# A change to a kernel

A Trainium2 kernel in Tile for eight cores. Each change is traced through the code before it is run; then its result is given, and at the end why.

## The inputs

From the reference program:

~~~python
kernel_name = 'mk_macaron_d1_jaxref_r8_800db0'
~~~

The reference program's inputs, by name, type and shape, before any split over the cores:

~~~text
L0_attn_x: bfloat16 [1, 2048, 128]
L0_attn_Wq: bfloat16 [128, 128]
L0_attn_Wk: bfloat16 [128, 128]
L0_attn_Wv: bfloat16 [128, 128]
L0_attn_Wo: bfloat16 [128, 128]
L0_attn_gn_weight: bfloat16 [128]
L0_attn_gn_bias: bfloat16 [128]
L0_ffn_Wqkv: bfloat16 [6, 128, 3072]
L0_ffn_q_scale: bfloat16 [6, 64]
L0_ffn_k_scale: bfloat16 [6, 64]
L0_ffn_Wo: bfloat16 [6, 1024, 128]
L0_ffn_ln_g: bfloat16 [6, 128]
L0_ffn_ln_b: bfloat16 [6, 128]
L0_ffn_W1: bfloat16 [6, 128, 682]
L0_ffn_b1: bfloat16 [6, 682]
L0_ffn_W2: bfloat16 [6, 341, 128]
L0_ffn_b2: bfloat16 [6, 128]
~~~

## The kernel

This version passes the check below. Parts that the changes do not touch are left out, as marked.

~~~python
import math
from contextlib import ExitStack
import ml_dtypes
import numpy as np
import concourse.bass as bass
import concourse.tile as tile
from concourse import mybir
F32 = mybir.dt.float32
BF = mybir.dt.bfloat16
ALU = mybir.AluOpType
ACT = mybir.ActivationFunctionType
AX = mybir.AxisListType
DEP = 6
OWN = 256
TK = 288
TX = 289
LNEXP = "natural_log_exp_and_others"
NEG = -1.0e30
def input_shard_spec():
    return {}
def _consts():
    bf = ml_dtypes.bfloat16
# ... lines 23 to 31 left out
    c = {"tabs": tabs.astype(bf)}
    p = np.arange(128)
    ident = np.eye(128)
    c["ident"] = ident.astype(bf)
    c["identf"] = ident.astype(np.float32)
    c["cm"] = (ident - 1.0 / 128).astype(np.float32)
    c["cmb"] = c["cm"].astype(bf)
    c["mean"] = np.full((128, 128), 1.0 / 128).astype(bf)
    d2 = np.zeros((128, 32))
    for cc in range(32):
        d2[64 * (cc % 2) : 64 * (cc % 2) + 64, cc] = 1
    c["d2"] = d2.astype(bf)
    e2 = np.zeros((128, 2, 128))
    for h in range(4):
        e2[32 * h, h % 2, 0:64] = 1
        e2[32 * h + 1, h % 2, 64:128] = 1
    c["e2"] = e2.astype(bf)
    oh = np.zeros((128, 2, 32))
    eb = np.zeros((128, 2, 2, 128))
    for k in range(2):
        for pp in range(128):
            oh[pp, k, 4 * k + pp // 32] = 1
            for g in range(4):
                eb[32 * g + 4 * k + pp // 32, k, g % 2, pp] = 1
    c["oh"] = oh.astype(bf)
    c["eb"] = eb.astype(bf)
    r = np.arange(32)[:, None]
    j = (np.arange(128) % 64)[None, :]
    mb = np.where((j >= r) & (j <= r + 32), 0.0, NEG)
    c["mb"] = np.tile(mb, (4, 1)).astype(bf)
    ohq = np.tile(np.eye(32), (4, 8))
    c["ohq"] = ohq.astype(bf)
    onesrow = np.zeros((8, 128, 2, 162))
    onesrow[:, ::32] = 1
    onesrow[0, :, 0, 0:33] = 0
    c["onesrow"] = onesrow.astype(bf)
    m0 = np.stack([np.tile(mb, (4, 1))] * 8)
    m0[0, :, 0:32] = NEG
    c["m0"] = m0.astype(bf)
    fl = np.ones((8, 128, 1))
    fl[0] = 0
    c["flag"] = fl.astype(np.float32)
    gam = 1.0 - np.exp(np.linspace(math.log(1 / 32.0), math.log(1 / 512.0), 8))
# ... lines 75 to 97 stand in the diff
    def __init__(self, tc, ins, outs, es, pid, safe):
        self.tc, self.ins, self.outs, self.pid, self.safe = tc, ins, outs, pid, safe
        self.nc = tc.nc
        ep = es.enter_context
        self.cp = ep(tc.tile_pool(name="cp" + "s" * safe, bufs=1))
        self.wp = ep(tc.tile_pool(name="wp" + "s" * safe, bufs=1))
        self.wk = ep(tc.tile_pool(name="wk" + "s" * safe, bufs=1))
        self.w1 = ep(tc.tile_pool(name="w1" + "s" * safe, bufs=1))
        self.st = ep(tc.tile_pool(name="st" + "s" * safe, bufs=1))
        self.w2 = ep(tc.tile_pool(name="w2" + "s" * safe, bufs=2))
        self.pm = ep(tc.tile_pool(name="pm" + "s" * safe, bufs=2, space=bass.MemoryType.PSUM))
        self.psim = ep(tc.tile_pool(name="psim" + "s" * safe, bufs=1, space=bass.MemoryType.PSUM))
        self.pre = self.add1 = self.w2mm = None
        self.gelus = []
    def px(self, s, shape, dt=F32):
        return self.pm.tile(shape, dt, name=f"px{s}", tag=f"px{s}")
    def sb(self, i, shape, dt=F32):
        return self.psim.tile(shape, dt, name=f"S{i}", tag=f"S{i}")
    def load_consts(self):
        nc, cp = self.nc, self.cp
        pid = self.pid
        C = _consts()
        self.c = {}
        ins = self.ins
# ... lines 122 to 124 left out
        ho = ((pid + 7) % 8) * 256 + 223
        nc.sync.dma_start(out=self.xin[0:33, 0, :], in_=xr[bass.ds(ho, 33), :])
        for i in range(2):
            nc.sync.dma_start(out=self.xin[:, 1 + i, :], in_=xr[bass.ds(pid * 256 + 128 * i, 128), :])
        def pack(keys, q, core=False):
            arrs = [C[k] for k in keys]
            if core:
                flat = np.concatenate([a.reshape(8, 128, -1) for a in arrs], 2)
            else:
                flat = np.concatenate([a.reshape(128, -1) for a in arrs], 1)
            dt = F32 if flat.dtype == np.float32 else BF
            d = nc.inline_tensor(flat, name=f"c{int(self.safe)}_{keys[0]}")
            t = cp.tile([128, flat.shape[-1]], dt, name="k_" + keys[0])
            q.dma_start(out=t[:], in_=d[bass.ds(pid, 1)].rearrange("o p f -> (o p) f") if core else d[:])
            o = 0
            for k, a in zip(keys, arrs):
                shp = a.shape[2:] if core else a.shape[1:]
                n = int(np.prod(shp))
                v = t[:, o : o + n]
                if len(shp) > 1:
                    names = "abc"[: len(shp)]
                    v = v.rearrange(f"p ({' '.join(names)}) -> p {' '.join(names)}", **dict(zip(names, shp)))
# ... lines 147 to 154 stand in the diff
        q.dma_start(out=rows[6:12, :], in_=ins["L0_ffn_ln_b"][:, :])
        q.dma_start(out=rows[12:13, :], in_=ins["L0_attn_gn_weight"][:].rearrange("(o f) -> o f", o=1))
        q.dma_start(out=rows[13:14, :], in_=ins["L0_attn_gn_bias"][:].rearrange("(o f) -> o f", o=1))
        qs = self.wk.tile([6, 2, 64], BF, name="qs", tag="U1")
        for k, name in enumerate(("q", "k")):
            q.dma_start(out=qs[:, k, :], in_=ins[f"L0_ffn_{name}_scale"][:, :])
        self.qs = qs
# ... lines 162 to 174 stand in the diff
        for i in range(2):
            q.dma_start(
                out=b1r[0:65:32, i, :, 0:341], in_=ins["L0_ffn_b1"][3 * i : 3 * i + 3, :].rearrange("o (t c) -> o t c", t=2)
            )
            q.dma_start(out=b2r[0:65:32, i, :], in_=ins["L0_ffn_b2"][3 * i : 3 * i + 3, :])
        self.rows, self.b1r, self.b2r = rows, b1r, b2r
        self.eps = cp.tile([128, 1], F32, name="eps")
        nc.vector.memset(self.eps[:], 1e-5)
        self.seen = cp.tile([128, 256], F32, name="seen")
        nc.gpsimd.memset(self.seen[:], 0.0)
        self.ones1 = cp.tile([128, 1], F32, name="ones1")
# ... lines 186 to 188 left out
    def small_params(self):
        nc, cp = self.nc, self.cp
        ps = self.px(0, [128, 64], BF)
        idn = self.c["ident"]
        rep = self.wk.tile([6, 2, 2, 4, 32], BF, name="rep", tag="U0")
        for k in range(2):
            nc.vector.tensor_copy(
                rep[:, k], self.qs[:, k, :].rearrange("l (t d) -> l t d", t=2).unsqueeze(2).to_broadcast([6, 2, 4, 32])
            )
        nc.tensor.transpose(ps[:, 0:14], self.rows[:], idn[0:14, 0:14])
        for i in range(4):
            nc.tensor.transpose(
                ps[:, 20 + 6 * i : 26 + 6 * i], rep[:, i // 2, i % 2].rearrange("l r d -> l (r d)"), idn[0:6, 0:6]
            )
        self.col = cp.tile([128, 44], F32, name="col")
        nc.vector.tensor_copy(self.col[:, 0:14], ps[:, 0:14])
# ... lines 205 to 210 stand in the diff
        W["v"] = self.st.tile([128, 1024], BF, name="wv", tag="wv")
        nc.sync.dma_start(out=W["v"][:], in_=ins["L0_ffn_Wqkv"][l, :, 2048:3072])
        W["o"] = self.st.tile([128, 8, 128], BF, name="wo", tag="wo")
        nc.sync.dma_start(out=W["o"][:], in_=ins["L0_ffn_Wo"][l].rearrange("(c p) f -> p c f", p=128))
        W["qk"] = self.wp.tile([128, 2048], BF, name=f"wqk{l}")
        raw = self.st.tile([128, 2048], BF, name="wqkr", tag="wqkr")
        nc.sync.dma_start(out=raw[:], in_=ins["L0_ffn_Wqkv"][l, :, 0:2048])
        W["raw"] = raw
        if l == 0:
            self.order_qk(0, W)
        W["w1"] = self.wp.tile([128, 2, 342], BF, name=f"w1{l}")
        nc.gpsimd.memset(W["w1"][:, :, 341:342], 0.0)
        nc.sync.dma_start(out=W["w1"][:, :, 0:341], in_=ins["L0_ffn_W1"][l].rearrange("p (t c) -> p t c", t=2))
        W["w2"] = self.wp.tile([114, 3, 128], BF, name=f"w2{l}")
        nc.gpsimd.memset(W["w2"][:, 2, :], 0.0)
        nc.sync.dma_start(out=W["w2"][:, 0:2, :], in_=ins["L0_ffn_W2"][l, 0:228, :].rearrange("(c p) f -> p c f", p=114))
        nc.sync.dma_start(out=W["w2"][0:113, 2, :], in_=ins["L0_ffn_W2"][l, 228:341, :])
        return W
    def order_qk(self, l, W):
        nc = self.nc
        src = W["raw"][:].rearrange("p (a h t d) -> p t a h d", a=8, h=4, t=2)
        dst = W["qk"][:].rearrange("p (a t h d) -> p t a h d", a=8, t=2, h=4)
        for t in range(2):
            i = (nc.gpsimd if l else nc.vector).tensor_copy(dst[:, t], src[:, t])
            if l:
                self.after(i, self.came)
    def tables(self, l, W):
# ... lines 238 to 240 left out
        for k in range(2):
            ca, sb_ = 20 + 12 * k + l, 26 + 12 * k + l
            for i, (tab, col, neg) in enumerate(((0, ca, 1.0), (1, sb_, -1.0), (0, sb_, 1.0), (1, ca, 1.0))):
                j = nc.gpsimd.tensor_scalar(
                    t8[:, k, i % 2, i // 2, :], tabs[:, 2 * k + tab, :], self.col[:, col : col + 1], neg, ALU.mult, ALU.mult
                )
                if l:
                    self.after(j, self.came)
        W["t8"] = t8
    def prep_a(self, l, W, late=None):
        nc = self.nc
        pt = self.px(1, [128, 1024], BF)
# ... lines 253 to 256 left out
        b0 = 32 * (l % 3)
        one = self.c["onesrow"][b0 : b0 + 1, 1, 0:1]
        for u in range(2):
            pl = self.px(u, [128, 342])
            o, br = pl[b0 : b0 + 1, :], self.b1r[b0 : b0 + 1, l // 3, u, :]
            nc.tensor.matmul(
                o, lhsT=self.lnbb[:, l : l + 1], rhs=W["w1"][:, u, :], start=True, stop=False, tile_position=(0, b0),
                skip_group_check=True,
# ... lines 265 to 270 left out
        i = (nc.gpsimd if l else nc.vector).tensor_scalar(W["w1"][:], W["w1"][:], self.col[:, l : l + 1], None, ALU.mult)
        self.after(i, self.came)
        W["vt"] = wvt
    def prep_b(self, l, W, late=None):
        nc = self.nc
        wvt = W["vt"]
        M = self.wp.tile([128, 16, 128], BF, name=f"M{l}")
        for half in range(2):
            for e in range(2):
                pmm = self.px(e, [128, 512])
                for i in range(4):
                    p = 4 * half + i
                    mm = nc.tensor.matmul(
                        pmm[:, 128 * i : 128 * i + 128],
                        lhsT=wvt[64 * e : 64 * e + 64, 128 * p : 128 * p + 128],
                        rhs=W["o"][64 * e : 64 * e + 64, p, :],
                        start=True, stop=True, tile_position=(64 * e, 0),
                    )
                    if self.w2mm is not None:
                        self.after(mm, self.w2mm)
                dst = M[:].rearrange("p (a b) f -> p b a f", b=2)[:, e, 4 * half : 4 * half + 4, :]
                src = pmm[:].rearrange("p (a f) -> p a f", f=128)
                if e and late is None:
                    nc.vector.tensor_copy(dst, src)
                else:
                    i = nc.scalar.activation(dst, src, ACT.Copy)
                    if late is not None:
                        self.after(i, late)
        W["M"] = M
    def lnexp(self):
        if self.pre is not None and not self.gelus:
            return
        i = self.nc.scalar.preload_act_table_set(LNEXP)
        for g in self.gelus:
            self.after(i, g)
        self.pre, self.gelus = i, []
    def after(self, i, j):
        self.tc.add_manual_dep(
            i.ins, j.ins.name, mybir.DependencyInfo(mybir.DependencyClass.NoSync, mybir.DependencyReason.DATA), reason="order"
        )
# ... lines 311 to 313 left out
        )
    def tact(self, *a, **k):
        i = self.nc.scalar.activation(*a, **k)
        if self.pre is not None:
            self.after(i, self.pre)
        return i
    def ln_rstd(self, s, xc, n, rstd):
        nc = self.nc
        sq = self.wk.tile([128, TX], BF, name="lnsq", tag=f"lnsq{s}")
        nc.scalar.activation(sq[:, 0:n], xc[:, 0:n], ACT.Square)
        var = self.px(s, [128, n])
# ... lines 325 to 338 stand in the diff
    def attn(self, W):
        nc, c = self.nc, self.c
        X = self.X
        wq = W["qk"][:].rearrange("p (k g t m) -> p k g t m", k=2, g=4, t=2)
        t8 = W["t8"]
        xs = self.w2.tile([128, TK], BF, name="xs", tag="xs")
        KR = self.wk.tile([128, 2, 4, TK], BF, name="KR", tag="KR")
        d = [dict(), dict()]
        banks = {(0, 1): ("S0", "S1", "S2"), (1, 1): ("S3", "px1"), (1, 0): ("S0", "S1"), (0, 0): ("S2", "S3")}
        def shift(s):
            n, k0 = self.NK[s], self.K0[s]
            nc.vector.tensor_copy(xs[0:64, k0 : k0 + n], X[s][0:64, 2 : 2 + n])
            i = nc.vector.tensor_copy(xs[64:128, k0 : k0 + n], X[s][64:128, 1 : 1 + n])
            if s == 0 and self.add1 is not None:
                self.after(self.add1, i)
        def keysT(s):
            px = self.px(s, [128, 2, 128], BF)
            for i in range(4):
                nc.tensor.transpose(
                    px[64 * (i % 2) : 64 * (i % 2) + 64, i // 2, :], xs[:, 128 * s + 32 * i : 128 * s + 32 * i + 64], c["ident"][:],
                    tile_position=(0, 64 * (i % 2)),
                )
            Xw = self.wk.tile([128, 2, 128], BF, name="Xw", tag=f"Xw{s}")
            d[s]["Xw"] = Xw
            return nc.vector.tensor_copy(Xw[:], px[:])
        def span(s, k):
            return (self.K0[s], self.NK[s]) if k else (32 + 128 * s, 128)
        def proj(s, k):
            p0, n = span(s, k)
            qb = self.wk.tile([128, 8, n], BF, name="qb", tag=f"qb{s}{k}")
            sq = self.wk.tile([128, 8, n], BF, name="sq", tag=f"sq{s}{k}")
            if k:
                d[s]["ss"] = self.px(s, [128, self.NK[s]])
            per = 512 // n
            for b, tag in enumerate(banks[s, k]):
                cs = list(range(per * b, min(8, per * b + per)))
                ps = (self.pm if tag[0] == "p" else self.psim).tile([128, len(cs), n], F32, name=tag, tag=tag)
                for j, cc in enumerate(cs):
                    nc.tensor.matmul(ps[:, j, :], lhsT=wq[:, k, cc % 4, cc // 4], rhs=xs[:, p0 : p0 + n], start=True, stop=True)
                if (s, k, b) in ((0, 1, 1), (0, 0, 1)):
                    nc.vector.tensor_copy(qb[:, cs[0] : cs[-1] + 1, :], ps[:])
                else:
                    nc.scalar.activation(qb[:, cs[0] : cs[-1] + 1, :], ps[:], ACT.Copy)
            d[s]["qb", k], d[s]["sq", k] = qb, sq
        def squares(s, k):
            p0, n = span(s, k)
            qb, sq, ss = d[s]["qb", k], d[s]["sq", k], d[s]["ss"]
            for t in range(2):
                sl = slice(4 * t, 4 * t + 4)
# ... lines 388 to 391 left out
                for g in range(4):
                    o = self.NK[s] - n
                    mm = nc.tensor.matmul(
# ... lines 395 to 399 left out
        def rot(s, k):
            p0, n = span(s, k)
# ... lines 402 to 408 left out
            mb = self.w1.tile([128, 2, 4, n], BF, name="mb", tag=f"mb{s}{k}")
            shp = [128, 2, 4, n]
            nc.vector.tensor_tensor(ma, qb, t8[:, k, 0, :, p0 : p0 + n].unsqueeze(2).to_broadcast(shp), ALU.mult)
            d[s]["mb", k] = nc.vector.tensor_tensor(mb[:], qb[:, ::-1], t8[:, k, 1, :, p0 : p0 + n].unsqueeze(2).to_broadcast(shp), ALU.mult)
# ... lines 413 to 415 left out
            def add():
# ... lines 417 to 435 left out
        def norm(s, k):
            p0, n = span(s, k)
# ... lines 438 to 441 left out
            for j in range(2):
                for b in range(2):
                    r = slice(64 * b, 64 * b + 64)
                    d[s]["pb", k] = nc.tensor.matmul(
                        pb[b][:, j, :], lhsT=c["eb"][r, k, j, :], rhs=rT[r, o : o + n], start=True, stop=True,
                        tile_position=(64 * b, 0),
# ... lines 448 to 467 left out
        def sim(s):
            S = [bank(s, h, [128, 256]) for h in range(4)]
# ... lines 470 to 477 left out
        def sim2(s, wi, behind=None):
            QR, S = d[s]["QR"], d[s]["S"]
            for wi in (wi,):
                for g in range(4):
                    for t in range(2):
                        for par in range(2):
                            i = 2 * wi + par
                            for h in range(4):
# ... lines 486 to 488 left out
                                mm = nc.tensor.matmul(
# ... lines 490 to 496 left out
        def soft(s):
            S = d[s]["S"]
# ... lines 499 to 505 left out
                    den[32 * h : 32 * h + 32, :], lhsT=c["d2"][:], rhs=P[:, h, :], start=True, stop=True, tile_position=(0, 32 * h)
# ... lines 507 to 516 left out
        def spread(s, behind=None):
            rd = d[s]["rd"]
            pd = [bank(s, 1 + i, [128, 2, 256]) for i in range(2)]
            for i in range(2):
                for h2 in range(2):
                    r = slice(64 * h2, 64 * h2 + 64)
                    mm = nc.tensor.matmul(
                        pd[h2][:, i, :], lhsT=c["e2"][r, i, :], rhs=rd[r, :], start=True, stop=True, tile_position=(64 * h2, 0)
# ... lines 525 to 533 left out
        def pv(s):
            P, Xw = d[s]["P"], d[s]["Xw"]
            U = self.wk.tile([128, 4, 4, 4, 32], BF, name="U", tag=f"U{s}")
            for wi in range(2):
                for par in range(2):
                    r = slice(64 * par, 64 * par + 64)
                    pu = bank(s, 3 + 2 * wi + par, [128, 4, 128])
                    d[s]["pv"] = mm = nc.tensor.matmul(
                        pu[:], lhsT=Xw[r, wi, :], rhs=P[r, :, 128 * wi : 128 * wi + 128], start=True, stop=True,
                        tile_position=(64 * par, 0),
# ... lines 544 to 546 left out
                    dst = U[:, 2 * wi + par].rearrange("p h g q -> p h (g q)")
# ... lines 548 to 554 left out
        def mout(s):
            U = d[s]["U"]
            po = bank(s, 7, [128, 4, 32])
            for g in range(4):
                for h in range(4):
                    mm = nc.tensor.matmul(
# ... lines 561 to 583 left out
        add = rot(0, 0)
# ... lines 585 to 587 left out
        self.after(d[1]["n", 0, 0], d[0]["mx"])
        self.after(d[0]["n", 1, 128], d[1]["n", 0, 0])
        self.after(d[0]["mb", 0], d[0]["n", 1, 128])
        add()
        norm(0, 0)
        self.after(d[0]["n", 1, 0], d[0]["n", 0, 0])
# ... lines 594 to 596 left out
        self.after(keysT(1), d[0]["n", 1, 0])
# ... lines 598 to 603 left out
        soft(0)
        pv(1)
        spread(0)
        pnorm(0)
        pv(0)
        mout(1)
        self.recv()
        mout(0)
        self.xcopy = nc.vector.tensor_copy(X[1][:, 0:2], X[0][:, 160:162])
    def recv(self):
        nc = self.nc
# ... lines 615 to 622 stand in the diff
        def head(s):
            n = self.XH[s] + 127
            xs = self.w2.tile([128, n], BF, name="xs2", tag=f"xs2{s}")
            i0 = nc.vector.tensor_copy(xs[0:64, :], X[s][0:64, 1 : 1 + n])
# ... lines 627 to 632 stand in the diff
            d[s + 2] = self.ln_rstd(s, xc, n, rstd)
            xn = self.wk.tile([128, n], BF, name="xn", tag=f"xn{s}")
            nc.vector.tensor_tensor(xn[:], xc[:], rstd[:, 0:n], ALU.mult)
            d[s] = xn
        def up(s):
            n = self.XH[s] + 127
            xn = d[s]
            hh = self.wk.tile([114, 3, n], BF, name="hh", tag=f"hh{s}")
            pp = [None, None]
            for u in (1, 0):
                pp[u] = self.sb(2 * s + u, [114, 3, n])
                for i in range(3):
                    mm = nc.tensor.matmul(
                        pp[u][:, i, :], lhsT=self.b1r[b0 : b0 + 1, l // 3, u, 114 * i : 114 * i + 114],
                        rhs=c["onesrow"][b0 : b0 + 1, s, 0:n], start=(i == 0), stop=False, tile_position=(b0, 0), skip_group_check=True,
                    )
                    self.after(mm, self.xcmm if (s, u) == (0, 1) else self.varmm)
            for u in (1, 0):
                for i in range(3):
                    nc.tensor.matmul(
                        pp[u][:, i, :], lhsT=W["w1"][:, u, 114 * i : 114 * i + 114], rhs=xn[:], start=False, stop=(i == 2),
                        skip_group_check=True,
                    )
            ge = self.wk.tile([114, 3, n], BF, name="ge", tag=f"ge{s}")
            gi = nc.scalar.activation(ge[:], pp[1][:], ACT.Gelu)
            for i in d[2:]:
                self.after(gi, i)
            self.gelus.append(gi)
            nc.vector.tensor_tensor(hh[:], pp[0][:], ge[:], ALU.mult)
            d[s] = hh
        def down(s):
            n = self.XH[s] + 127
            hh = d[s]
            po = self.px(s, [128, n])
            nc.tensor.matmul(
                po[:], lhsT=self.b2r[b0 : b0 + 1, l // 3, :], rhs=c["onesrow"][b0 : b0 + 1, s, 0:n], start=True, stop=False,
                tile_position=(b0, 0), skip_group_check=True,
            )
            for i in range(3):
# ... lines 672 to 777 stand in the diff
                Ws.append(self.load_w(l + 1))
            self.lnexp()
            if first and l == 0:
                self.tables(0, Ws[0])
            self.attn(Ws[l])
            if first and l + 1 < DEP:
                self.order_qk(l + 1, Ws[l + 1])
                self.tables(l + 1, Ws[l + 1])
            if first and l == 1:
# ... lines 787 to 808 stand in the diff
        a = self.wk.tile([128, 256], F32, name="sfa", tag="sfa")
        nc.vector.tensor_copy(a[:], S[:])
        for wi in range(2):
            cs = slice(128 * wi, 128 * wi + 128)
            pt = self.px(s, [128, 128])
            nc.tensor.transpose(pt[:], a[:, cs], idf[:])
            m = self.wk.tile([128, 2], F32, name="sfm", tag="sfm")
            nc.vector.tensor_reduce(m[:], pt[:].rearrange("c (w k) -> c w k", w=2), AX.X, ALU.max)
            mw = self.wk.tile([128, 2, 64], F32, name="sfw", tag="sfw")
            nc.vector.tensor_copy(mw[:], m[:].unsqueeze(2).to_broadcast([128, 2, 64]))
            pm = self.px(s, [128, 128])
            nc.tensor.transpose(pm[:], mw[:].rearrange("c w k -> c (w k)"), idf[:])
            nc.vector.tensor_tensor(a[:, cs], a[:, cs], pm[:], ALU.subtract)
        return a[:]
    def late_loads(self):
        nc, cp = self.nc, self.cp
        for f in self.rest:
            f()
        wr = cp.tile([128, 4, 128], BF, name="wr")
        for i, k in enumerate("qkvo"):
            nc.sync.dma_start(out=wr[:, i, :], in_=self.ins["L0_attn_W" + k][:, :])
        pw = self.px(0, [128, 4, 128], BF)
        for i in range(4):
# ... lines 832 to 837 stand in the diff
            o = x0[:, 33 + 128 * i : 161 + 128 * i]
            nc.vector.scalar_tensor_tensor(o, self.X[i][:, self.XH[i] : self.XH[i] + 128], 0.5, o, ALU.mult, ALU.add)
    def run(self, flag):
        nc, cp = self.nc, self.cp
        self.load_consts()
# ... lines 843 to 849 stand in the diff
        px = self.px(0, [128, 512], BF)
# ... lines 851 to 874 stand in the diff
        for i in range(2):
            nc.tensor.transpose(pf[:, i, :], x0[:, 33 + 128 * i : 161 + 128 * i], c["identf"][:])
        yo = cp.tile([128, 257], BF, name="yo")
        top = cp.tile([128, 1], F32, name="top")
        nc.vector.tensor_scalar(self.seen[:], self.seen[:], 1600.0, None, ALU.is_le)
        nc.vector.tensor_reduce(top[:], self.seen[:], AX.X, ALU.min)
        nc.vector.tensor_scalar(yo[:, 256:257], top[:], -1.0, 1.0, ALU.mult, ALU.add)
        nc.vector.tensor_copy(yo[:, 0:256], pf[:].rearrange("p a b -> p (a b)"))
        yg = cp.tile([128, 8, 257], BF, name="yg")
        self.gather(yg, yo[:])
        out = self.outs[0][0].rearrange("(r i p) f -> i p r f", r=8, i=2)
        for i, q in enumerate((nc.sync, nc.scalar)):
            q.dma_start(out=out[i], in_=yg[:, :, 128 * i : 128 * i + 128])
        if self.safe:
            return
        bad = cp.tile([128, 1], F32, name="bad")
        nc.vector.tensor_reduce(bad[:], yg[:, :, 256:257].rearrange("p r o -> p (r o)"), AX.X, ALU.add)
        pb = self.px(0, [1, 1])
        nc.tensor.matmul(pb[:], lhsT=bad[:], rhs=self.ones1[:], start=True, stop=True)
        nc.vector.tensor_scalar(flag[:], pb[:], 0.0, None, ALU.is_gt)
def kernel(tc, ins, outs):
    nc = tc.nc
    pid = nc.partition_id()
    with ExitStack() as keep:
        pool = keep.enter_context(tc.tile_pool(name="keep", bufs=1))
        flag = pool.tile([1, 1], mybir.dt.int32, name="flag")
        with ExitStack() as es:
            K(tc, ins, outs, es, pid, False).run(flag)
        again = nc.values_load(flag[0:1, 0:1], min_val=0, max_val=1)
        with tc.If(again > 0):
            with ExitStack() as es:
                K(tc, ins, outs, es, pid, True).run(None)
~~~

## The check

Each version is built for the chip and then run in the instruction-level simulator with its race detector on. The run must end, and the outputs must be finite and agree with the reference within bounds. A version can fail by a data race, a semaphore race, a deadlock, NaN or inf, wrong values, a read of memory that it has not written, or a refusal by the build. The simulator fills memory that was never written with NaN and refuses most reads of bytes that still belong to an earlier tile. Tile gives a tile its slot at its first write; tiles of one tag take their slots in the order in which the code first writes them, while other ready work may be reordered; a deadlock over slots is found when the kernel is built. The race detector takes semaphore waits and drains, with what follows from them, as order. Queue order serves between TensorE's matmuls and transposes, except in the row-tile case below; on another engine it does not order a compute instruction's write after an earlier compute instruction's read, whatever the distance. It also counts as data races, when nothing orders them, two engines on one PSUM bank and 32-partition quadrant, reads included; two matmuls from different row tiles of one tiling mode into one bank and quadrant; and two Pool instructions in which different Q7 cores both read or both write the same 16 partitions, the cores being counted from each operand's start partition. A wait on an engine's compute instruction covers its earlier compute instructions. Most reads of SBUF or PSUM bytes last written under another tensor's name are refused, padding included.

## Change 1, to the kernel above

~~~diff
--- before.py
+++ after.py
@@ -75,23 +75,22 @@
     hp = p // 16
     gp = gam[hp]
     s = np.arange(128)
-    D = np.zeros((128, 2, 8, 128))
+    D = np.zeros((128, 8, 128))
     for h in range(8):
         d0 = s[None, :] - s[:, None]
-        D[:, 0, h] = np.where(d0 >= 0, gam[h] ** np.maximum(d0, 0), 0)
-        D[:, 1, h] = gam[h] ** (d0 + 128)
+        D[:, h] = np.where(d0 >= 0, gam[h] ** np.maximum(d0, 0), 0)
     c["dec"] = D.astype(bf)
-    c["qdec"] = (gp[:, None] ** (np.arange(256)[None, :] + 1)).astype(bf)
-    c["kdec"] = np.stack([gam[None, hp] ** (255 - (s[:, None] + 128 * k)) for k in range(2)], 1).astype(bf)
+    c["qdec"] = (gp[:, None] ** np.arange(256)[None, :]).astype(bf)
+    c["kdec"] = np.stack([gam[None, hp] ** -(s[:, None] + 128.0 * k) for k in range(2)], 1).astype(bf)
     hm = np.zeros((128, 8))
     hm[p, hp] = 1
     c["hm"] = hm.astype(np.float32)
+    c["hmp"] = np.stack([hp % 2 == 0, hp % 2 == 1], 1).astype(np.float32)
     c["b16"] = (hm @ hm.T / (2048.0 * 16.0)).astype(np.float32)
-    c["hrow"] = np.broadcast_to(hm.T[None], (128, 8, 128)).astype(bf)
     rw = np.zeros((8, 128, 8))
     for rk in range(8):
         for r2 in range(rk):
-            rw[rk, :, r2] = gp ** (256 * (rk - 1 - r2))
+            rw[rk, :, r2] = gp ** (256 * (rk - r2))
     c["rw"] = rw.astype(np.float32)
     return c
 class K:
@@ -147,8 +146,9 @@
                 self.c[k] = v
                 o += n
         q = nc.scalar
-        pack(["cm", "identf"] if self.safe else ["cm"], nc.sync)
-        pack(["ident", "mean"], nc.sync)
+        pack(["ident", "mean", "cmb"], nc.sync)
+        if self.safe:
+            pack(["identf"], nc.sync)
         pack(["flag", "rw"], q, True)
         rows = self.wk.tile([14, 128], BF, name="rows", tag="P0")
         q.dma_start(out=rows[0:6, :], in_=ins["L0_ffn_ln_g"][:, :])
@@ -162,13 +162,12 @@
         pack(["tabs"], q)
         self.first = self.load_w(0)
         q = nc.sync
-        pack(["oh", "eb", "mb", "ohq", "d2", "e2", "cmb"], q)
+        pack(["oh", "eb", "mb", "ohq", "d2", "e2"], q)
         pack(["m0", "onesrow"], q, True)
-        self.rest = [lambda: pack(["dec", "qdec", "kdec", "hrow"], nc.sync)]
-        if self.safe:
-            self.rest.append(lambda: pack(["hm", "b16"], nc.sync))
-        else:
-            self.rest.append(lambda: pack(["identf", "hm", "b16"], nc.sync))
+        self.rest = [
+            lambda: pack(["dec", "qdec", "kdec"], nc.sync),
+            lambda: pack(([] if self.safe else ["identf"]) + ["hm", "hmp", "b16", "cm"], nc.sync),
+        ]
         b2r = cp.tile([65, 2, 128], BF, name="b2r")
         b1r = cp.tile([65, 2, 2, 342], BF, name="b1r")
         nc.gpsimd.memset(b1r[:], 0.0)
@@ -205,6 +204,8 @@
         nc.vector.tensor_copy(self.col[:, 20:44], ps[:, 20:44])
         self.lnbb = cp.tile([128, 6], BF, name="lnbb")
         nc.vector.tensor_copy(self.lnbb[:], ps[:, 6:12])
+        self.gnb = cp.tile([128, 1], BF, name="gnb")
+        nc.vector.tensor_copy(self.gnb[:], ps[:, 13:14])
     def load_w(self, l):
         nc, ins = self.nc, self.ins
         W = {}
@@ -325,14 +326,6 @@
         self.varmm = nc.tensor.matmul(var[:], lhsT=self.c["mean"][:], rhs=sq[:, 0:n], start=True, stop=True)
         self.tact(var[:], var[:], ACT.Ln, bias=self.eps[:])
         return self.tact(rstd[:, 0:n], var[:], ACT.Exp, scale=-0.5)
-    def ln_full(self, s, x, dst):
-        nc = self.nc
-        n = x.shape[1]
-        xc = self.px(s, [128, n])
-        nc.tensor.matmul(xc[:], lhsT=self.c["cm"][:], rhs=x, start=True, stop=True)
-        rstd = self.w1.tile([128, TX], F32, name="rstd", tag=f"rstd{s}")
-        self.ln_rstd(s, xc, n, rstd)
-        nc.vector.tensor_tensor(dst, xc[:], rstd[:, 0:n], ALU.mult)
     NK = (160, 128)
     K0 = (0, 160)
     XH = (34, 2)
@@ -615,8 +608,8 @@
         hg = self.w2.tile([128, 8, 34], F32, name="hg", tag="hg")
         self.gather(hg, self.X[1][:, 96:130])
         src = hg[:, bass.ds((self.pid + 7) % 8, 1), :].rearrange("p o f -> p (o f)")
-        self.came = nc.gpsimd.tensor_scalar(self.X[0][:, 0:34], src, self.c["flag"][:], None, ALU.mult)
-    def ffn(self, W, l):
+        self.came = nc.vector.tensor_scalar(self.X[0][:, 0:34], src, self.c["flag"][:], None, ALU.mult)
+    def ffn(self, W, l, x0=None):
         nc, c, X = self.nc, self.c, self.X
         d = [None] * 4
         b0 = 32 * (l % 3)
@@ -627,6 +620,13 @@
             i1 = nc.vector.tensor_copy(xs[64:128, :], X[s][64:128, 0:n])
             if s == 0:
                 self.after(self.xcopy, i1)
+            elif x0 is not None:
+                for u in range(2):
+                    j = nc.vector.scalar_tensor_tensor(
+                        hb[:, u, :], X[u][:, self.XH[u] : self.XH[u] + 128], 0.5, x0[:, 33 + 128 * u : 161 + 128 * u],
+                        ALU.mult, ALU.add,
+                    )
+                    self.after(j, i1)
             xc = self.px(s, [128, n])
             self.xcmm = nc.tensor.matmul(xc[:], lhsT=c["cmb"][:], rhs=xs[:], start=True, stop=True)
             rstd = self.w1.tile([128, TX], F32, name="rstd", tag=f"rstd{s}")
@@ -672,106 +672,166 @@
                 self.w2mm = nc.tensor.matmul(po[:], lhsT=W["w2"][:, i, :], rhs=hh[:, i, :], start=False, stop=(i == 2), skip_group_check=True)
             xx = X[s][:, 1 : 1 + n]
             self.add1 = nc.vector.tensor_tensor(xx, po[:], xx, ALU.add)
+        def downc(s):
+            hh, o = d[s], self.XH[s] - 1
+            for i in range(3):
+                nc.tensor.matmul(zc[s][:], lhsT=self.w2c[:, i, :], rhs=hh[:, i, o : o + 128], start=False, stop=(i == 2), skip_group_check=True)
+        if x0 is not None:
+            hb = self.cp.tile([128, 2, 128], BF, name="hb")
+            zc = [None, None]
         head(0)
         head(1)
         for s in range(2):
             up(s)
+            if x0 is not None:
+                zc[s] = self.px(s, [128, 128])
+                nc.tensor.matmul(zc[s][:], lhsT=c["cmb"][:], rhs=hb[:, s, :], start=True, stop=False, skip_group_check=True)
+                nc.tensor.matmul(
+                    zc[s][:], lhsT=self.b2c[b0 : b0 + 1, :], rhs=c["onesrow"][b0 : b0 + 1, 1, 0:128], start=False, stop=False,
+                    tile_position=(b0, 0), skip_group_check=True,
+                )
+        if x0 is not None:
+            downc(0)
+            downc(1)
         for s in range(2):
             down(s)
-    def retention(self, z, x1):
-        nc, c, cp = self.nc, self.c, self.cp
+        if x0 is not None:
+            return zc
+    def retention(self, zc, x0):
+        nc, c, cp, X = self.nc, self.c, self.cp, self.X
         wt = self.wt
-        qT = cp.tile([128, 256], BF, name="r_qT")
-        kT = cp.tile([128, 256], BF, name="r_kT")
-        pq = self.px(0, [128, 512])
-        nc.tensor.matmul(pq[:, 0:256], lhsT=wt[:, 0, :], rhs=z[:], start=True, stop=True)
-        nc.tensor.matmul(pq[:, 256:512], lhsT=wt[:, 1, :], rhs=z[:], start=True, stop=True)
-        nc.scalar.activation(qT[:], pq[:, 0:256], ACT.Copy)
-        nc.vector.tensor_copy(kT[:], pq[:, 256:512])
+        z = cp.tile([128, 256], BF, name="z")
+        qT = cp.tile([128, 2, 128], BF, name="r_qT")
+        kT = cp.tile([128, 2, 128], BF, name="r_kT")
+        qe = cp.tile([128, 2, 2, 128], BF, name="r_qe")
+        qd = cp.tile([128, 256], BF, name="r_qd")
         kn = cp.tile([128, 2, 128], BF, name="r_kn")
         vn = cp.tile([128, 2, 128], BF, name="r_vn")
-        for s in range(2):
-            pk = self.px(1, [128, 256])
-            nc.tensor.matmul(pk[:], lhsT=z[:, 128 * s : 128 * s + 128], rhs=wt[:, 1:3, :], start=True, stop=True)
+        ve = cp.tile([128, 2, 2, 128], BF, name="r_ve")
+        nc.gpsimd.memset(ve[:], 0.0)
+        pq = []
+        for s in range(2):
+            sl = slice(128 * s, 128 * s + 128)
+            rstd = self.w1.tile([128, TX], F32, name="rstd", tag=f"rstd{s}")
+            self.ln_rstd(s, zc[s], 128, rstd)
+            nc.vector.tensor_tensor(z[:, sl], zc[s][:], rstd[:, 0:128], ALU.mult)
+        for s in range(2):
+            sl = slice(128 * s, 128 * s + 128)
+            pk = self.sb(s, [128, 256])
+            nc.tensor.matmul(pk[:], lhsT=z[:, sl], rhs=wt[:, 1:3, :], start=True, stop=True)
             nc.vector.tensor_tensor(kn[:, s, :], pk[:, 0:128], c["kdec"][:, s, :], ALU.mult)
             nc.scalar.activation(vn[:, s, :], pk[:, 128:256], ACT.Copy)
-        pS = self.px(0, [128, 128])
+            pq.append(self.sb(2 + s, [128, 2, 128]))
+            for i in range(2):
+                nc.tensor.matmul(pq[s][:, i, :], lhsT=wt[:, i, :], rhs=z[:, sl], start=True, stop=True)
+            nc.scalar.activation(kT[:, s, :], pq[s][:, 1, :], ACT.Copy)
+        hmb = c["hm"][:].unsqueeze(2).to_broadcast([128, 8, 16])
+        pS = self.sb(0, [128, 128])
         for s in range(2):
             nc.tensor.matmul(pS[:], lhsT=kn[:, s, :], rhs=vn[:, s, :], start=(s == 0), stop=(s == 1))
-        hmb = c["hm"][:].unsqueeze(2).to_broadcast([128, 8, 16])
         Sm = cp.tile([128, 8, 16], F32, name="r_Sm")
         nc.vector.tensor_tensor(Sm[:], pS[:].rearrange("p (h e) -> p h e", e=16), hmb, ALU.mult)
         Sl = cp.tile([128, 16], F32, name="r_Sl")
         nc.vector.tensor_reduce(Sl[:], Sm[:].rearrange("p h e -> p e h"), AX.X, ALU.add)
+        for s in range(2):
+            nc.vector.tensor_tensor(
+                qe[:, s], pq[s][:, 0, :].unsqueeze(1).to_broadcast([128, 2, 128]),
+                c["hmp"][:].unsqueeze(2).to_broadcast([128, 2, 128]), ALU.mult,
+            )
+            nc.scalar.activation(qT[:, s, :], pq[s][:, 0, :], ACT.Copy)
         Sg = cp.tile([128, 8, 16], F32, name="r_Sg")
         self.gather(Sg, Sl[:])
-        vm = self.wk.tile([128, 2, 8, 128], BF, name="r_vm", tag="U0")
-        for s in range(2):
-            nc.vector.tensor_tensor(vm[:, s], c["hrow"][:], vn[:, s, :].unsqueeze(1).to_broadcast([128, 8, 128]), ALU.mult)
-        qm = self.wk.tile([128, 8, 256], BF, name="r_qm", tag="U1")
-        for h in range(8):
-            nc.vector.tensor_scalar(qm[:, h, :], qT[:], c["hm"][:, h : h + 1], None, ALU.mult)
-        py = self.psim.tile([128, 256], F32, name="py", tag="S0")
-        A = [self.wk.tile([128, 8, 128], BF, name=f"r_A{i}", tag=("qb00", "qb10", "qb11")[i]) for i in range(3)]
-        combos = [(0, 0, 0), (0, 1, 1), (1, 1, 0)]
-        for i, (s, t, d) in enumerate(combos):
-            for hh in range(2):
-                pa = self.px(hh, [128, 512])
-                nc.tensor.matmul(
-                    pa[:], lhsT=kT[:, 128 * s : 128 * s + 128], rhs=qm[:, 4 * hh : 4 * hh + 4, 128 * t : 128 * t + 128],
-                    start=True, stop=True,
-                )
-                nc.vector.tensor_tensor(
-                    A[i][:, 4 * hh : 4 * hh + 4, :], pa[:].rearrange("p (h t) -> p h t", t=128),
-                    c["dec"][:, d, 4 * hh : 4 * hh + 4, :], ALU.mult,
-                )
+        for s in range(2):
+            nc.gpsimd.tensor_tensor(qd[:, 128 * s : 128 * s + 128], qT[:, s, :], c["qdec"][:, 128 * s : 128 * s + 128], ALU.mult)
+            v = vn[:, s, :].rearrange("p (j e d) -> p e j d", j=4, e=2)
+            for e in range(2):
+                nc.gpsimd.tensor_copy(ve[:, s, e, :].rearrange("p (j e d) -> p e j d", j=4, e=2)[:, e], v[:, e])
+        A = [self.wk.tile([128, 8, 128], BF, name=f"r_A{i}", tag=("qb00", "qb10")[i]) for i in range(2)]
+        py = self.sb(1, [128, 256])
+        for s in range(2):
+            for b in range(2):
+                pa = self.px(b, [128, 512])
+                for i in range(2):
+                    r = slice(64 * b + 32 * i, 64 * b + 32 * i + 32)
+                    nc.tensor.matmul(
+                        pa[:, 256 * i : 256 * i + 256], lhsT=kT[r, s, :], rhs=qe[r, s].rearrange("p e t -> p (e t)"),
+                        start=True, stop=True, tile_position=(64 * b + 32 * i, 0),
+                    )
+                o = A[s][:, 4 * b : 4 * b + 4, :].rearrange("p h t -> p (h t)")
+                de = c["dec"][:, 4 * b : 4 * b + 4, :].rearrange("p h t -> p (h t)")
+                if b:
+                    raw = self.wk.tile([128, 512], BF, name="r_raw", tag=f"U{s}")
+                    nc.scalar.activation(raw[:], pa[:], ACT.Copy)
+                    nc.vector.tensor_tensor(o, raw[:], de, ALU.mult)
+                else:
+                    nc.vector.tensor_tensor(o, pa[:], de, ALU.mult)
+        p0 = self.sb(2, [128, 128])
+        nc.tensor.matmul(p0[:], lhsT=kn[:, 0, :], rhs=vn[:, 0, :], start=True, stop=True)
+        S0 = cp.tile([128, 8, 16], BF, name="r_S0")
+        nc.vector.tensor_tensor(S0[:], p0[:].rearrange("p (h e) -> p h e", e=16), hmb, ALU.mult)
+        for s in range(2):
+            for j in range(4):
+                for e in range(2):
+                    nc.tensor.matmul(
+                        py[32 * j : 32 * j + 32, 128 * s : 128 * s + 128], lhsT=ve[:, s, e, 32 * j : 32 * j + 32],
+                        rhs=A[s][:, 2 * j + e, :], start=(s == 0 and e == 0), stop=False, tile_position=(0, 32 * j),
+                        skip_group_check=True,
+                    )
+        nc.tensor.matmul(
+            py[:, 128:256], lhsT=S0[:].rearrange("p h e -> p (h e)"), rhs=qd[:, 128:256], start=False, stop=False, skip_group_check=True
+        )
         Sw = cp.tile([128, 8, 16], F32, name="r_Sw")
         nc.vector.tensor_tensor(Sw[:], Sg[:], c["rw"][:].unsqueeze(2).to_broadcast([128, 8, 16]), ALU.mult)
         Si = cp.tile([128, 16], F32, name="r_Si")
         nc.vector.tensor_reduce(Si[:], Sw[:].rearrange("p r e -> p e r"), AX.X, ALU.add)
         Sb = cp.tile([128, 8, 16], BF, name="r_Sb")
         nc.vector.tensor_tensor(Sb[:], hmb, Si[:].unsqueeze(1).to_broadcast([128, 8, 16]), ALU.mult)
-        qd = cp.tile([128, 256], BF, name="r_qd")
-        nc.vector.tensor_tensor(qd[:], qT[:], c["qdec"][:], ALU.mult)
-        nc.tensor.matmul(py[:], lhsT=Sb[:].rearrange("p h e -> p (h e)"), rhs=qd[:], start=True, stop=False, skip_group_check=True)
-        for i, (s, t, d) in enumerate(combos):
-            for h in range(8):
-                nc.tensor.matmul(
-                    py[:, 128 * t : 128 * t + 128], lhsT=vm[:, s, h, :], rhs=A[i][:, h, :], start=False,
-                    stop=(i == 2 and h == 7), skip_group_check=True,
-                )
-        y = cp.tile([128, 256], F32, name="r_y")
-        ys = cp.tile([128, 256], F32, name="r_ys")
+        nc.tensor.matmul(py[:], lhsT=Sb[:].rearrange("p h e -> p (h e)"), rhs=qd[:], start=False, stop=True, skip_group_check=True)
+        ys = cp.tile([128, 256], BF, name="r_ys")
         st = cp.tile([128, 2], F32, name="r_st")
-        nc.scalar.activation(y[:], py[:], ACT.Copy, accum_out=st[:, 0:1])
         nc.scalar.activation(ys[:], py[:], ACT.Square, accum_out=st[:, 1:2])
+        nc.vector.tensor_reduce(st[:, 0:1], py[:], AX.X, ALU.add)
         sg = cp.tile([128, 8, 2], F32, name="r_sg")
         self.gather(sg, st[:])
-        s2 = cp.tile([128, 2], F32, name="r_s2")
-        nc.vector.tensor_reduce(s2[:], sg[:].rearrange("p r e -> p e r"), AX.X, ALU.add)
-        pz = self.px(0, [128, 2])
-        nc.tensor.matmul(pz[:], lhsT=c["b16"][:], rhs=s2[:], start=True, stop=True)
-        mv = cp.tile([128, 8], F32, name="r_mv")
-        nc.vector.tensor_copy(mv[:, 0:2], pz[:])
-        nc.vector.tensor_tensor(mv[:, 2:3], mv[:, 0:1], mv[:, 0:1], ALU.mult)
-        nc.vector.tensor_tensor(mv[:, 3:4], mv[:, 1:2], mv[:, 2:3], ALU.subtract)
-        self.tact(mv[:, 4:5], mv[:, 3:4], ACT.Ln, bias=self.eps[:])
-        self.tact(mv[:, 5:6], mv[:, 4:5], ACT.Exp, scale=-0.5)
-        nc.vector.tensor_tensor(mv[:, 6:7], mv[:, 5:6], self.col[:, 12:13], ALU.mult)
-        nc.vector.tensor_tensor(mv[:, 7:8], mv[:, 0:1], mv[:, 6:7], ALU.mult)
-        nb = cp.tile([128, 1], F32, name="r_nb")
-        nc.vector.tensor_tensor(nb[:], self.col[:, 13:14], mv[:, 7:8], ALU.subtract)
+        for s in range(2):
+            t = cp.tile([128, 128], F32, name=f"r_t{s}")
+            o = x0[:, 33 + 128 * s : 161 + 128 * s]
+            nc.gpsimd.tensor_scalar(t[:], X[s][:, self.XH[s] : self.XH[s] + 128], 0.5, self.gnc[:], ALU.mult, ALU.add)
+            nc.gpsimd.tensor_tensor(o, o, t[:], ALU.add)
+        xc = [self.px(s, [128, 128]) for s in range(2)]
+        for s in range(2):
+            nc.tensor.matmul(
+                xc[s][:], lhsT=c["cm"][:], rhs=x0[:, 33 + 128 * s : 161 + 128 * s], start=True, stop=False, skip_group_check=True
+            )
+        pz = self.sb(0, [128, 8, 2])
+        nc.tensor.matmul(pz[:].rearrange("p r e -> p (r e)"), lhsT=c["b16"][:], rhs=sg[:].rearrange("p r e -> p (r e)"), start=True, stop=True)
+        mv = cp.tile([128, 5], F32, name="r_mv")
+        nc.vector.tensor_reduce(mv[:, 0:2], pz[:].rearrange("p r e -> p e r"), AX.X, ALU.add)
+        nc.vector.scalar_tensor_tensor(mv[:, 2:3], mv[:, 0:1], mv[:, 0:1], mv[:, 1:2], ALU.mult, ALU.subtract)
+        self.tact(mv[:, 3:4], mv[:, 2:3], ACT.Ln, scale=-1.0, bias=self.eps[:])
+        self.tact(mv[:, 4:5], mv[:, 3:4], ACT.Exp, scale=-0.5)
         yn = cp.tile([128, 256], BF, name="r_yn")
-        nc.vector.tensor_scalar(yn[:], y[:], mv[:, 6:7], nb[:], ALU.mult, ALU.add)
-        pr = self.px(1, [128, 256])
-        nc.tensor.matmul(pr[:], lhsT=wt[:, 3, :], rhs=yn[:], start=True, stop=True)
-        nc.vector.tensor_tensor(x1[:, 33:TX], pr[:], x1[:, 33:TX], ALU.add)
+        for s in (1, 0):
+            sl = slice(128 * s, 128 * s + 128)
+            nc.vector.tensor_scalar(yn[:, sl], py[:, sl], mv[:, 0:1], mv[:, 4:5], ALU.subtract, ALU.mult)
+            nc.tensor.matmul(xc[s][:], lhsT=self.wos[:, 1, :], rhs=yn[:, sl], start=False, stop=True, skip_group_check=True)
+        for s in (1, 0):
+            rstd = self.w1.tile([128, TX], F32, name="rstd", tag=f"rstd{s}")
+            self.ln_rstd(s, xc[s], 128, rstd)
+            o = self.XH[s]
+            nc.vector.tensor_tensor(X[s][:, o : o + 128], xc[s][:], rstd[:, 0:128], ALU.mult)
+            if s:
+                self.recv()
+        nc.vector.tensor_copy(X[1][:, 0:2], X[0][:, 160:162])
+        pr = self.sb(2, [128, 256])
+        nc.tensor.matmul(pr[:], lhsT=self.wos[:, 0, :], rhs=yn[:], start=True, stop=True)
+        nc.vector.tensor_tensor(x0[:, 33:TX], pr[:], x0[:, 33:TX], ALU.add)
     def gather(self, dst, src):
         with self.tc.collective(replica_groups=[list(range(8))], shared_outs=[dst[:]], sems=1) as cc:
             (recv,) = cc.sems
             cc.remote_dma_broadcast_einops(dst[:], src, remote_sem=recv, repeat="R p f -> S p R f")
             cc.wait_inc(recv, 16, acquire=[dst[:]])
-    def stack(self, Ws, first):
+    def stack(self, Ws, first, x0=None):
         self.add1 = None
         for l in range(DEP):
             if first and l + 1 < DEP:
@@ -787,22 +847,13 @@
                 self.late_loads()
             if first and l + 1 < DEP:
                 self.prep_a(l + 1, Ws[l + 1], self.uevac)
-            self.ffn(Ws[l], l)
+            if first and l + 1 == DEP:
+                self.centre_w2(Ws[l])
+            zc = self.ffn(Ws[l], l, x0 if l + 1 == DEP else None)
             if first and l + 1 < DEP:
                 self.lnexp()
                 self.prep_b(l + 1, Ws[l + 1], self.pre)
-    def split(self, x):
-        nc = self.nc
-        nc.vector.tensor_copy(self.X[0][:, 1:162], x[:, 0:161])
-        self.came = nc.vector.tensor_copy(self.X[1][:, 1:130], x[:, 160:TX])
-    def halo(self, x):
-        nc = self.nc
-        hg = self.w2.tile([128, 8, 33], F32, name="hg33", tag="hg")
-        snd = self.w2.tile([128, 33], F32, name="snd33", tag="snd")
-        nc.vector.tensor_copy(snd[:], x[:, TX - 33 : TX])
-        self.gather(hg, snd[:])
-        src = hg[:, bass.ds((self.pid + 7) % 8, 1), :].rearrange("p o f -> p (o f)")
-        nc.vector.tensor_scalar(x[:, 0:33], src, self.c["flag"][:], None, ALU.mult)
+        return zc
     def less_max(self, s, S):
         nc = self.nc
         idf = self.c["identf"]
@@ -832,6 +883,28 @@
             nc.tensor.transpose(pw[:, i, :], wr[:, i, :], self.c["ident"][:])
         self.wt = cp.tile([128, 4, 128], BF, name="wt")
         nc.vector.tensor_copy(self.wt[:], pw[:])
+        self.wos = cp.tile([128, 2, 128], BF, name="wos")
+        nc.gpsimd.tensor_scalar(self.wos[:, 0, :], self.wt[:, 3, :], self.col[:, 12:13], None, ALU.mult)
+        pc = self.px(0, [128, 129])
+        nc.tensor.matmul(pc[:, 128:129], lhsT=self.wt[:, 3, :], rhs=self.gnb[:], start=True, stop=True)
+        self.centred(self.wos[:, 0, :], self.wos[:, 1, :], 1.0, "wo")
+        self.gnc = cp.tile([128, 1], F32, name="gnc")
+        nc.vector.tensor_copy(self.gnc[:], pc[:, 128:129])
+    def centred(self, src, dst, f, name, b=0):
+        nc = self.nc
+        m = self.cp.tile([128, 2], F32, name="m_" + name)
+        n = src.shape[0]
+        mm = m[b : b + n, :]
+        nc.vector.tensor_reduce(mm[:, 0:1], src, AX.X, ALU.add)
+        nc.gpsimd.tensor_scalar(mm[:, 1:2], mm[:, 0:1], -1.0 / 128, None, ALU.mult)
+        nc.gpsimd.tensor_scalar(dst, src, mm[:, 1:2], f, ALU.add, ALU.mult)
+    def centre_w2(self, W):
+        cp = self.cp
+        self.w2c = cp.tile([114, 3, 128], BF, name="w2c")
+        for i in range(3):
+            self.centred(W["w2"][:, i, :], self.w2c[:, i, :], 0.5, f"w2{i}")
+        self.b2c = cp.tile([65, 128], BF, name="b2c")
+        self.centred(self.b2r[64:65, 1, :], self.b2c[64:65, :], 0.5, "b2", 64)
     def merge(self, x0):
         nc = self.nc
         for i in range(2):
@@ -843,7 +916,6 @@
         c = self.c
         Ws = [self.first]
         x0 = cp.tile([128, TX], F32, name="x0")
-        x = cp.tile([128, TX], F32, name="x")
         self.X = [cp.tile([128, 34 + 128], F32, name="xA"), cp.tile([128, 2 + 128], F32, name="xB")]
         for t in self.X:
             nc.gpsimd.memset(t[:], 0.0)
@@ -851,24 +923,25 @@
         nc.tensor.transpose(px[:, 0:33], self.xin[0:33, 0, :], c["ident"][0:33, 0:33])
         for i in range(2):
             nc.tensor.transpose(px[:, 64 + 128 * i : 192 + 128 * i], self.xin[:, 1 + i, :], c["ident"][:])
-        nc.vector.tensor_copy(x0[:, 0:33], px[:, 0:33])
-        nc.vector.tensor_copy(x0[:, 33:TX], px[:, 64:320])
+        xb = cp.tile([128, TX], BF, name="xb")
+        nc.vector.tensor_copy(xb[:, 0:33], px[:, 0:33])
+        nc.vector.tensor_copy(xb[:, 33:TX], px[:, 64:320])
+        xc = self.px(0, [128, TX])
+        nc.tensor.matmul(xc[:], lhsT=c["cmb"][:], rhs=xb[:], start=True, stop=True)
+        self.lnexp()
+        rstd = self.w1.tile([128, TX], F32, name="rstd", tag="rstd0")
+        self.ln_rstd(0, xc, TX, rstd)
+        XA, XB = self.X
+        nc.vector.scalar_tensor_tensor(XA[:, 1:34], xc[:, 0:33], c["flag"][:], rstd[:, 0:33], ALU.mult, ALU.mult)
+        nc.vector.tensor_tensor(XA[:, 34:162], xc[:, 33:161], rstd[:, 33:161], ALU.mult)
+        self.came = nc.vector.tensor_tensor(XB[:, 1:130], xc[:, 160:TX], rstd[:, 160:TX], ALU.mult)
         self.small_params()
-        self.lnexp()
-        self.ln_full(0, x0[:], x[:])
-        nc.vector.tensor_scalar(x[:, 0:33], x[:, 0:33], c["flag"][:], None, ALU.mult)
-        self.split(x)
+        self.after(nc.gpsimd.tensor_copy(x0[:, 33:TX], xb[:, 33:TX]), self.came)
         self.prep_a(0, Ws[0])
         self.prep_b(0, Ws[0], self.pre)
-        self.stack(Ws, True)
-        self.merge(x0)
+        zc = self.stack(Ws, True, x0)
         self.lnexp()
-        z = cp.tile([128, 256], BF, name="z")
-        self.ln_full(1, x0[:, 33:TX], z[:])
-        self.retention(z, x0)
-        self.halo(x0)
-        self.ln_full(0, x0[:], x[:])
-        self.split(x)
+        self.retention(zc, x0)
         self.stack(Ws, False)
         self.merge(x0)
         pf = self.px(0, [128, 2, 128])
~~~

### Trace

1. The diff, in order.
- `_consts`: `dec` falls to [128, 8, 128]; `qdec`, `kdec` and `rw` get new exponents; `hmp` is added and `hrow` removed.
- `load_consts`: `cmb` moves into the first pack; `cm`, `identf`, `hm`, `hmp` and `b16` load late.
- `small_params`: adds `gnb` from `ps[:, 13:14]`.
- `ln_full`, `split` and `halo` are removed.
- `recv`: the masking multiply moves from Pool to Vector.
- `ffn`: adds `hb`, `zc` on tags px0/px1, and `downc`.
- `retention`: rewritten over S0–S3, px0 and px1, with new tiles `qe`, `ve`, `S0` and row-tiled score matmuls.
- `stack`: passes `x0`, calls `centre_w2`, returns `zc`.
- `late_loads`: adds `wos` and `gnc`; `centred` and `centre_w2` are new methods.
- `run`: the first layer norm is inlined, with a new `xb`.

2. Decay algebra. `kdec` is gam^-(j), `qdec` is gam^i, and `rw` is gam^(256(rk-r2)). For a key j on rank r2 and a query i on rank rk the product is gam^(i-j+256(rk-r2)), which is the global distance. Rank 0 has no r2, so its state is zero. The largest `kdec` is 0.96875^-255, about 3300, finite in bf16. For the cross block, `S0` holds gam^-j and `qd[:, 128:256]` holds gam^(128+t), which gives gam^(128+t-j). This closes by arithmetic.

3. Initial reads. `xb` takes `px[:, 0:33]` and `px[:, 64:320]`, 33 + 256 = 289 columns, all written by transposes. `x0[:, 0:33]` is no longer written; do any readers remain? `x0[:, 33 + 128 * s : 161 + 128 * s]`, `x0[:, 33:TX]` and the transposes at the end all begin at 33. `ve` is cleared by `nc.gpsimd.memset(ve[:], 0.0)` before the partial copies, in tracked order. `b2c` is written only on row 64 and read at `b0` = 32·(5 % 3) = 64. No unwritten byte is met.

4. `zc` in `ffn`. Can the slots of px0 cycle? Per s the first writes are xc, var, `zc`, then `po`. With two slots, `zc` takes var's slot after the rstd activation, and `po` takes xc's slot after the `xn` multiply. In `retention` the next var needs `po` released, which happens at `add1`. No cycle appears. The three kinds of matmul into `zc[s]` are full-array `cmb`, a one-row bias at row tile 64, then full-array `w2c`. Only one of them is in a row-tiled mode, so there are never two row tiles of one mode.

5. Legality of Pool work. `qd`, the `ve` copies, `t`, `x0` adds, `wos` and `centred` have only SBUF operands: `pc` is read by Vector, and `pz` and `zc` also by Vector or ScalarE. The Trainium skill's PSUM page forbids GpSimd any PSUM operand; none of these touches it. `centred` at b=64 uses partition 64 for src, m and dst alike.

6. S-bank reuse. S0 carries `pk` (s=0), then `pS`, then `pz`; S1 carries `pk` (s=1), then `py`; S2 carries `pq[0]`, then `p0`, then `pr`; S3 carries `pq[1]`. Does any reuse precede its last reader? `p0` is written after both `qe` and `qT` reads of `pq[0]` in code order. `py` follows both `pk` reads. `pr` follows the `S0` read of `p0`. The releases can all occur.

7. `py` accumulation. For j=0, s=0, e=0, `start=True` clears the bank's bits in quadrant 0 and writes columns 0:128; e=1 adds. For j=3 the same holds in quadrant 3, position (0, 96). At s=1, e=0 there is no start, the bits of columns 128:256 are clear, so it overwrites; e=1 adds. Then `S0` and `Sb` add with K=128. All have row position 0; the different positions are column tiles in different quadrants. This one is sound.

8. The score matmuls. The lines are `pa = self.px(b, [128, 512])`, then for i in 0, 1: `r = slice(64 * b + 32 * i, 64 * b + 32 * i + 32)` and `pa[:, 256 * i : 256 * i + 256], lhsT=kT[r, s, :]`, with `tile_position=(64 * b + 32 * i, 0)`. First trip, s=0, b=0: i=0 uses row tile 0, K=32, M=128, writing bytes 0–1023 of one 2 KiB bank on all four quadrants. i=1 uses row tile 32, same K and M, writing bytes 1024–2047 of that same bank on the same quadrants. Next, s=0, b=1: row tiles 64 and 96 into one px1 bank. Last, s=1, b=1: again 64 and 96 into one bank.

9. Does anything order the pair? Both are TensorE instructions, adjacent in the loop, on disjoint columns, with no read between them and no `after`. Disjoint columns do not help: the PSUM page of the Trainium skill says different row tiles must not access one bank at the same time and leaves the synchronization to software; it reports the collision error, and silently wrong sums for tiny widths. Queue order does not count across row tiles of one tiling mode under the stated check, and the generated waits give a same-engine TensorE pair queue order only. Other row-tiled code separates banks: `prep_b` uses `self.px(e, ...)` with row 64·e, `norm` uses `pb[b]`, `spread` uses `pd[h2]`, and `pv` picks a bank by `par`. Here the bank is picked by b while i, a second row tile, shares it. The suspicion stands.

10. Other places. `mv` uses m² − E[y²] with `scale=-1.0`, giving the variance plus eps. `raw` on tag U{s} reuses the attention's U after its last reader, `mout`. `recv` on Vector still reads the gathered tile after `wait_inc`. `nc.vector.tensor_copy(X[1][:, 0:2], X[0][:, 160:162])` follows both X writes. No second fault is found.

11. Weighing. The four `pa` pairs lie in unconditional code on every schedule, and no printed line puts a wait between the two row tiles. Neither slot cycles nor unwritten reads showed up earlier, and the operands found are legal. The expected first failure is the race detector reporting two matmuls from different row tiles in one bank and quadrant.

Verdict before the run: it fails with a data race (chance of passing: 5 in 100).

### Result

The version failed with a data race.

~~~text
concourse.bass_interp.WorkerRaceCondition: Worker process crashed during simulation: 1 (exit code 1), 2 (exit code 1), 3 (exit code 1), 4 (exit code 1), 5 (exit code 1), 6 (exit code 1), 7 (exit code 1), 8 (exit code 1)
Worker 1 raised bass_rust.PsumBankConflict: PSUM bank conflict (core 0): PE WRITE(px0_4786) and the earlier PE WRITE(px0_4786) both use PSUM bank 0, partitions 0-31, and nothing orders them: the earlier instruction is PE instruction #5832 and engine PE is only synchronized with PE instructions through #5826. PSUM collision: two Tensor Engine matmuls from different row tiles (stationary operands at SBUF partitions 0 and 32, tiling mode 32x128) write the same PSUM bank quadrant (partitions 0-127 and 0-127) without ordering. The PE array runs different row tiles of one tiling mode concurrently; o [cut]
Prior Instruction I-4787 :  PE Matmult wait:S[DVE_88]>=343 out=[dt.float32@px0_4786_set:[[512, 128], [1, 256]]] in=[dt.bfloat16@r_qe_4723_set:[[512, 32], [1, 256]], dt.bfloat16@r_kT_4722_set:[[256, 32], [1, 128]]] start_tensor_calc=True stop_tensor_calc=True tile_size=(32, 128) tile_position=(0, 0) ldweights=False  layer=timed_kernel
Current Instruction I-4788 :  PE Matmult out=[dt.float32@px0_4786_set+256:[[512, 128], [1, 256]]] in=[dt.bfloat16@r_qe_4723_set+16384:[[512, 32], [1, 256]], dt.bfloat16@r_kT_4722_set+8192:[[256, 32], [1, 128]]] start_tensor_calc=True stop_tensor_calc=True tile_size=(32, 128) tile_position=(32, 0) ldweights=False  update:S[PE_88]+=2 layer=timed_kernel
Prior Instruction Traceback:
File "kernel.py", line 975, in kernel
K(tc, ins, outs, es, pid, False).run(flag)
File "kernel.py", line 944, in run
self.retention(zc, x0)
File "kernel.py", line 756, in retention
nc.tensor.matmul(
Current Instruction
~~~

## Trying a fix

Steps 8 and 9 found this fault: I-4787 and I-4788 are the pair `s=0, b=0`, `tile_position` (0, 0) and (32, 0), in bank 0 of `px0_4786`. The earlier instruction is PE #5832, and engine PE is only synchronized through #5826. Each row tile needs its own PSUM tile, for every `s` and `b`.

~~~diff
--- before.py
+++ after.py
@@ -751,19 +751,20 @@
         for s in range(2):
             for b in range(2):
-                pa = self.px(b, [128, 512])
                 for i in range(2):
+                    pa = self.px(b, [128, 256])
                     r = slice(64 * b + 32 * i, 64 * b + 32 * i + 32)
                     nc.tensor.matmul(
-                        pa[:, 256 * i : 256 * i + 256], lhsT=kT[r, s, :], rhs=qe[r, s].rearrange("p e t -> p (e t)"),
+                        pa[:], lhsT=kT[r, s, :], rhs=qe[r, s].rearrange("p e t -> p (e t)"),
                         start=True, stop=True, tile_position=(64 * b + 32 * i, 0),
                     )
-                o = A[s][:, 4 * b : 4 * b + 4, :].rearrange("p h t -> p (h t)")
-                de = c["dec"][:, 4 * b : 4 * b + 4, :].rearrange("p h t -> p (h t)")
-                if b:
-                    raw = self.wk.tile([128, 512], BF, name="r_raw", tag=f"U{s}")
-                    nc.scalar.activation(raw[:], pa[:], ACT.Copy)
-                    nc.vector.tensor_tensor(o, raw[:], de, ALU.mult)
-                else:
-                    nc.vector.tensor_tensor(o, pa[:], de, ALU.mult)
+                    h = 4 * b + 2 * i
+                    o = A[s][:, h : h + 2, :].rearrange("p h t -> p (h t)")
+                    de = c["dec"][:, h : h + 2, :].rearrange("p h t -> p (h t)")
+                    if b:
+                        raw = self.wk.tile([128, 256], BF, name="r_raw", tag=f"U{s}")
+                        nc.scalar.activation(raw[:], pa[:], ACT.Copy)
+                        nc.vector.tensor_tensor(o, raw[:], de, ALU.mult)
+                    else:
+                        nc.vector.tensor_tensor(o, pa[:], de, ALU.mult)
         p0 = self.sb(2, [128, 128])
         nc.tensor.matmul(p0[:], lhsT=kn[:, 0, :], rhs=vn[:, 0, :], start=True, stop=True)
~~~

Each `pa` now holds one matmul. The two slots of its tag give the pair separate banks, and a slot is reused only after its evacuation, which followed the earlier matmul. Heads `4 * b + 2 * i` and the next one keep their places in `A[s]`. Each px tag gets four tiles instead of two, all released in order, and no space is added. The remaining risk is a later fault in `retention` or the second stack that the crash hid. Chance of passing: 77 in 100.

The patched version passed the check.

The pass confirms that separate banks remove the pair and that no later fault stops this check; the patched version was not run on a chip. It cures the fault. "Each row tile needs its own PSUM tile" is too strong: an ordering wait between the two would also do. It adds order: `s=1` waits for the evacuations of `s=0`, and the second `raw` half waits for the first one's multiply.

## Why change 1 failed

The rule stands in the message and in the Trainium skill's PSUM page: different row tiles of one tiling mode must not write one bank and quadrant at the same time, and software must order them. Before the change the score matmuls took whole `kT` and the masked `qm`, all 128 rows, so there was one row position and queue order served.

A chip would be expected to fail too: that page reports the collision error, measured for such pairs at four or more fp32 columns, and these write 256 each (this kernel not run on a chip).

The trace in hindsight. The forecast was right. Steps 8 and 9 decided it, and they hold, as does step 2's 0.96875^-255, about 3300.

Step 1 says without limit that `identf` loads late, which holds only where `self.safe` is off: the safe run packs it at once with `pack(["identf"], nc.sync)`. Step 10 rests `raw` on `mout` as the last reader of U, whose lines are partly left out. The result bears out step 9's statement that queue order does not serve across row tiles of one tiling mode. The patched version leaves the decay constants, the `py` accumulation, the Pool work and `zc` in `ffn` untouched, so its pass speaks for those in the simulator.

To carry over. When a change splits matmuls into row tiles, list the row position and the PSUM tile of each output: two row positions of one tiling mode writing one bank and quadrant need an ordering wait, an explicit drain or separate banks, even on disjoint columns.
